# A dedicated lead-in step (segment -1) for every engine, with more of segment 0's FFN tiles and the second key and query split moved earlier

A Trainium2 kernel in raw Bass, reviewed for correctness before it was run.

## The reference

~~~python
import numpy as np
import jax
import jax.numpy as jnp
def _softmax(x, axis=-1):
    return jax.nn.softmax(x, axis=axis)
def _gelu(x):
    return jax.nn.gelu(x, approximate=True)
def _silu(x):
    return jax.nn.silu(x)
def _sigmoid(x):
    return jax.nn.sigmoid(x)
def _layernorm(x, axis=-1, eps=1e-05):
    m = jnp.mean(x, axis=axis, keepdims=True)
    v = jnp.var(x, axis=axis, keepdims=True)
    return (x - m) / jnp.sqrt(v + eps)
def _scatter_add(tgt, idx, src, axis=0):
    return tgt.at[idx].add(src)
def _segment_sum(src, seg, n):
    return jax.ops.segment_sum(src, seg, n)
kernel_name = 'mk_prb_d1_jaxref_r4_0bb327'
def setup_inputs(seed: int=0):
    np.random.seed(seed)
    _w = jnp.asarray
    def _L0_attn_setup():
        import jax, jax.numpy as jnp
        import numpy as np
        H = 16
        SEG = 512
        DIL = 8
        BLOCK_M = 64
        key = jax.random.key(seed)
        k1, k2, k3 = jax.random.split(key, 3)
        B, M, D = (2, 2048, 256)
        x = jax.random.normal(k1, (B, M, D), dtype=jnp.float32)
        Wqkv = jax.random.normal(k2, (3 * D, D), dtype=jnp.float32) * 0.02
        Wout = jax.random.normal(k3, (D, D), dtype=jnp.float32) * 0.02
        return {'x': x, 'Wqkv': Wqkv, 'Wout': Wout}
    _L0_attn_in = _L0_attn_setup()
    def _L0_ffn_setup():
        import jax, jax.numpy as jnp
        import numpy as np
        HIDDEN = 256
        INTER = 1024
        key = jax.random.key(seed)
        k1, k2, k3, k4, k5 = jax.random.split(key, 5)
        hidden_states = jax.random.normal(k1, (4, 512, HIDDEN), dtype=jnp.float32)
        W1 = jax.random.normal(k2, (HIDDEN, INTER), dtype=jnp.float32) * (1.0 / np.sqrt(HIDDEN))
        b1 = jax.random.normal(k3, (INTER,), dtype=jnp.float32) * 0.02
        W2 = jax.random.normal(k4, (INTER, HIDDEN), dtype=jnp.float32) * (1.0 / np.sqrt(INTER))
        b2 = jax.random.normal(k5, (HIDDEN,), dtype=jnp.float32) * 0.02
        return {'hidden_states': hidden_states, 'W1': W1, 'b1': b1, 'W2': W2, 'b2': b2}
    _L0_ffn_in = _L0_ffn_setup()
    _d = {'L0_attn_x': _L0_attn_in['x'], 'L0_attn_Wqkv': _L0_attn_in['Wqkv'], 'L0_attn_Wout': _L0_attn_in['Wout'], 'L0_ffn_W1': _L0_ffn_in['W1'], 'L0_ffn_b1': _L0_ffn_in['b1'], 'L0_ffn_W2': _L0_ffn_in['W2'], 'L0_ffn_b2': _L0_ffn_in['b2']}
    _x0 = _d['L0_attn_x']
    _d['L0_attn_x'] = jax.random.normal(jax.random.fold_in(jax.random.key(seed), 1), (16, 1024, 256), dtype=_x0.dtype)
    del _x0
    return _d
def reference(L0_attn_x, L0_attn_Wqkv, L0_attn_Wout, L0_ffn_W1, L0_ffn_b1, L0_ffn_W2, L0_ffn_b2):
    def _L0_attn_ref(x, Wqkv, Wout):
        import jax, jax.numpy as jnp
        import numpy as np
        H = 16
        SEG = 512
        DIL = 8
        BLOCK_M = 64
        B, M, D = x.shape
        hd = D // H
        scale = hd ** (-0.5)
        S = M // SEG
        Kn = SEG // DIL
        nb = SEG // BLOCK_M
        qkv = jnp.einsum('bmd,ed->bme', x, Wqkv).reshape(B, M, 3, H, hd)
        qkv = jnp.transpose(qkv, (2, 0, 3, 1, 4))
        q, k, v = (qkv[0] * scale, qkv[1], qkv[2])
        q4 = q.reshape(B, H, S, SEG, hd)
        k4 = k.reshape(B, H, S, SEG, hd)[:, :, :, ::DIL]
        v4 = v.reshape(B, H, S, SEG, hd)[:, :, :, ::DIL]
        scores = jnp.einsum('bhspd,bhskd->bhspk', q4, k4)
        scores = scores.reshape(B, H, S, nb, BLOCK_M, Kn)
        c = jnp.max(scores, axis=4, keepdims=True)
        w = jnp.exp(scores - c)
        den = jnp.sum(w, axis=-1) + 1e-10
        num = jnp.einsum('bhsnmk,bhskd->bhsnmd', w, v4)
        out = num / den[..., None]
        out = out.reshape(B, H, M, hd)
        out = jnp.transpose(out, (0, 2, 1, 3)).reshape(B, M, D)
        return jnp.einsum('bmd,ed->bme', out, Wout)
    def _L0_ffn_ref(hidden_states, W1, b1, W2, b2):
        import jax, jax.numpy as jnp
        import numpy as np
        HIDDEN = 256
        INTER = 1024
        h = jax.nn.relu(jnp.einsum('bsh,hi->bsi', hidden_states, W1) + b1)
        return jnp.einsum('bsi,ih->bsh', h, W2) + b2
    x = L0_attn_x
    xn = _layernorm(x, axis=-1)
    x = x + _L0_attn_ref(xn, L0_attn_Wqkv, L0_attn_Wout) + _L0_ffn_ref(xn, L0_ffn_W1, L0_ffn_b1, L0_ffn_W2, L0_ffn_b2)
    return x
_drawn_inputs = setup_inputs
def setup_inputs(seed=0):
    import zlib
    import numpy as np
    out = dict(_drawn_inputs(seed))
    spreads = {}
    factors = {'L0_attn_Wqkv': 5.357, 'L0_attn_Wout': 5.332, 'L0_ffn_b1': 4.93, 'L0_ffn_b2': 3.541}
    for name, (base, spread) in spreads.items():
        noise = np.random.default_rng([zlib.crc32(name.encode()), seed]).standard_normal(out[name].shape)
        drawn = base * np.exp(spread * noise) if base else spread * noise
        out[name] = jnp.asarray(drawn.astype(out[name].dtype))
    for name, factor in factors.items():
        out[name] = (out[name] * factor).astype(out[name].dtype)
    return out
~~~

## The kernel before

This version passed the check below.

Parts that the change does not touch are left out, as marked.

~~~python
from contextlib import ExitStack
import concourse.bass as bass
from concourse import mybir
F32 = mybir.dt.float32
F32R = mybir.dt.float32r
ALU = mybir.AluOpType
ACT = mybir.ActivationFunctionType
AX = mybir.AxisListType
P = 128
H = 16
HD = 16
SEG = 512
DIL = 8
BLOCK_M = 64
KEYS = SEG // DIL
T = SEG // P
NB = SEG // BLOCK_M
PB = P // NB
PAIRS = H // 2
PW = 2 * HD
PR = 3 * PW
QUADS = 2
D = H * HD
DH = D // P
EPS = 1e-5
GUARD = 1e-10
def ln_attention_ffn(nc, x, wq_t, wkv_t, wout_t, w1, b1, w2, b2, out):
    NSEG = x.shape[0] * x.shape[1] // SEG
    INTER = w1.shape[1]
    NH = INTER // P
    SCALE = float(HD) ** -0.5
    HBUF = 4
    LAG = 2
    EARLY = 4
    YB = 2
    PAIR_ORDER = [half * (PAIRS // 2) + j for j in range(PAIRS // 2) for half in range(DH)]
    Q_PACKED = 16 * 3
    K_PACKED = 16 * 3
    assert D == 256 and x.shape[2] == D and NSEG % 2 == 0 and NH == PAIRS and 2 * KEYS == P
    assert T == 4 and PB * NB == P
    x_rows = x.rearrange("b (s p t) d -> (b s) p t d", p=P, t=T)
    x_key_rows = x.rearrange("b (k i) d -> (b k) i d", i=DIL)[:, 0]
    out_rows = out.rearrange("b (s p t) d -> (b s) p t d", p=P, t=T)
    with ExitStack() as ctx:
        def sb(name, shape, dt):
            return ctx.enter_context(nc.sbuf_tensor(name, shape, dt))
        def sem(name):
            return ctx.enter_context(nc.semaphore(name))
# ... lines 49 to 78 left out
        k_dram = nc.dram_tensor("k_dram", [2, PAIRS // 2, PW, DH * P], F32).ap()
# ... lines 80 to 85 left out
        den_dram = nc.dram_tensor("den_dram", [P // PW, 2, QUADS, SEG], F32).ap()
        rden_dram = nc.dram_tensor("rden_dram", [P // PW, 2, QUADS, SEG], F32).ap()
# ... lines 88 to 97 left out
        def bank(name):
            return ctx.enter_context(nc.psum_tensor(name, [P, SEG], F32))
        misc_banks = ctx.enter_context(nc.psum_tensor("misc", [P, 2, SEG], F32))
        misc = [misc_banks[:, i] for i in range(2)]
        h_bank = [bank(f"h_bank{i}") for i in range(2)]
        s_banks = ctx.enter_context(nc.psum_tensor("s_banks", [P, 2, SEG], F32))
# ... lines 104 to 170 left out
        rden_ready = sem("rden_ready")
        att_ready = sem("att_ready")
        att_hi = sem("att_hi")
        att_lo = sem("att_lo")
        h_psum = sem("h_psum")
        h_ready = sem("h_ready")
        h_hi = sem("h_hi")
        h_lo = sem("h_lo")
        h_used = sem("h_used")
        y_psum = sem("y_psum")
        y_ready = sem("y_ready")
        y_stored = [sem(f"y_stored{i}") for i in range(2)]
        def lead(s):
            return isinstance(s, int) and s == -1
        def query_banks(s):
            return y_bank if isinstance(s, int) and s == -2 else h_bank
        def past(count):
            return max(count, 0) if isinstance(count, int) else count
        def iterations(eng, first_step, step):
            def fixed(s):
                step(s, s % 2, s >= 0, 0 <= s + 1 < NSEG, s + 2 < NSEG, s + 3 < NSEG)
            first_step()
            for s in range(-1, 2):
                fixed(s)
            with eng.Fori(1, NSEG // 2 - 2) as half:
                step(half * 2, 0, True, True, True, True)
                step(half * 2 + 1, 1, True, True, True, True)
            for s in range(NSEG - 4, NSEG):
                fixed(s)
        def tiles(par):
            return T + 1 - par
        def tile_steps(s, ffn):
            if isinstance(s, int) and s == -1:
                return {i: i for i in range(LAG, EARLY)}, {i: i - LAG for i in range(LAG, EARLY)}
            if isinstance(s, int) and s == 0:
# ... lines 206 to 214 left out
        def w1_half(tile, half):
            return tile[:, :, half * (INTER // 2):(half + 1) * (INTER // 2)]
        def w2_half(tile, half):
            return tile[:, half * (NH // 2):(half + 1) * (NH // 2)]
        def f32(tile):
# ... lines 220 to 222 left out
        def _(sp):
            def load_x(seg, par):
                sp.dma_start(x_raw[:, par], x_rows[seg]).then_inc(x_loaded[par], 16)
            def load_keys(seg):
                sp.dma_start(x_keys[:], x_key_rows[bass.ds(seg * KEYS, P)]).then_inc(x_keys_loaded, 16)
            def first_step():
                load_keys(0)
                load_x(0, 0)
                sp.dma_start(wkv_raw, wkv_t.rearrange("(c p) n -> p c n", p=P)).then_inc(wkv_loaded, 16)
                sp.dma_start(wq_raw, wq_t.rearrange("(c p) n -> p c n", p=P)).then_inc(wq_loaded, 16)
                sp.dma_start(w1_raw, w1.rearrange("(c p) n -> p c n", p=P)).then_inc(w1_loaded, 16)
                sp.dma_start(w2_raw, w2.rearrange("(c p) n -> p c n", p=P)).then_inc(w2_loaded, 16)
                load_x(1, 1)
                sp.dma_start(b1_cols[:], b1).then_inc(const_loaded, 16)
                sp.dma_start(b2_rows[:], b2.partition_broadcast(P)).then_inc(const_loaded, 16)
                wout_heads = wout_t.rearrange("(c j a d) n -> c a j d n", c=DH, a=2, d=HD)
                for c in range(DH):
                    for a in range(2):
                        sp.dma_start(wout_raw[a::2, c], wout_heads[c, a]).then_inc(wout_loaded, 16)
                keys_to_dram(-2)
                pack(-2, 0)
                pack_keys(-2)
                for j in range(1, PAIRS // 2):
                    pack(-2, j)
            def keys_to_dram(s):
                sp.wait_ge(k_hi, s + 3)
                sp.dma_start(k_dram[0].rearrange("j d n -> (j d) n"),
                             f32(k_part[0][:]).rearrange("p c n -> p (c n)")).then_inc(k_out, 16)
                sp.wait_ge(k_lo, s + 3)
                sp.dma_start(k_dram[1].rearrange("j d n -> (j d) n"),
                             f32(k_part[1][:]).rearrange("p c n -> p (c n)")).then_inc(k_out, 16)
            def pack_keys(s):
                sp.wait_ge(k_out, (s + 3) * 32)
                for r, part in enumerate((0, 0, 1)):
                    sp.dma_start(f32(k_pack[PW * r:PW * (r + 1)]).rearrange("d j c n -> d j (c n)"),
                                 k_dram[part].rearrange("j d n -> d j n")).then_inc(k_packed, 16)
            def pack(s, j):
                if j == 0:
                    sp.wait_ge(q_hi, (s + 3) * DH)
                    sp.wait_ge(q_lo, (s + 3) * DH)
                for r, part in enumerate((0, 1, 0)):
                    sp.dma_start(f32(q_pack[PW * r:PW * (r + 1), j::PAIRS // 2, :]),
                                 f32(q_part[part][PW * j:PW * (j + 1)])).then_inc(pair_packed[j], 16)
            def den_to_dram(s):
                sp.wait_ge(num_den_ready, (s + 1) * QUADS)
                for a in range(2):
                    sp.dma_start(den_dram[:, a], num_den[1 - a::PW, :, a]).then_inc(den_out, 16)
            def den_spread(s):
                sp.wait_ge(den_out, (s + 1) * 32)
                sp.dma_start(den[:], den_dram.rearrange("j a q (c n) -> (j a q c) n", c=P // H)).then_inc(den_in, 16)
                sp.dma_start(num_den[1::2, :, 0], num_den[1::2, :, 1]).then_inc(num_merged, 16)
            def rden_to_dram(s):
                sp.wait_ge(rden_ready, s + 1)
                sp.dma_start(rden_dram.rearrange("j a q (c n) -> (j a q c) n", c=P // H), rden[:]).then_inc(rden_out, 16)
            def rden_spread(s):
                sp.wait_ge(rden_out, (s + 1) * 16)
                for j in range(P // PW):
                    sp.dma_start(rden_rows[PW * j:PW * (j + 1)].rearrange("p q n -> p (q n)"),
                                 rden_dram[j].rearrange("a q n -> a (q n)").unsqueeze(0).to_broadcast([HD, 2, QUADS * SEG])
                                 ).then_inc(rden_rows_in, 16)
            def step(s, par, ffn, attention, norm, load):
                if ffn:
                    rden_to_dram(s)
                if load:
                    sp.wait_ge(x_b2_ready, s + 2)
                    sp.wait_ge(xn_ready, s + 2)
                    load_x(s + 3, 1 - par)
                if load and par == 1:
                    sp.wait_ge(xn_keys_ready, s + 3)
                    load_keys(s + 3)
                if ffn:
                    rden_spread(s)
                if norm:
                    keys_to_dram(s)
                    pack(s, 0)
                    pack_keys(s)
                if isinstance(s, int) and s == -1:
                    den_to_dram(s + 1)
                if norm:
                    pack(s, 1)
                if isinstance(s, int) and s == -1:
                    den_spread(s + 1)
                elif attention:
                    den_to_dram(s + 1)
                if norm:
                    pack(s, 2)
                if attention and not (isinstance(s, int) and s == -1):
                    den_spread(s + 1)
                if norm:
                    pack(s, 3)
                if ffn and attention:
                    sp.wait_ge(y_ready, (s + 1) * YB)
                    sp.dma_start(out_rows[s], y[:, par]).then_inc(y_stored[par], 16)
                if ffn and not attention:
                    for b in range(YB):
                        sp.wait_ge(y_ready, s * YB + b + 1)
                        sp.dma_start(out_rows[s][:, 2 * b:2 * b + 2], y[:, par, 2 * b:2 * b + 2]).then_inc(y_stored[par], 16)
            iterations(sp, first_step, step)
            sp.wait_ge(y_stored[0], 16 * (NSEG // 2))
            sp.wait_ge(y_stored[1], 16 * (NSEG // 2 + 1))
        @block.gpsimd
        def _(pool):
            pool.memset(minus_half[:], -0.5).then_inc(consts_made, 1)
            pool.memset(eps[:], EPS).then_inc(consts_made, 1)
            pool.memset(identity[:], 0.0).then_inc(identity_zero, 1)
            pool.wait_ge(identity_zero, 1)
            pool.affine_select(out=identity[:], in_=identity[:], compare_op=ALU.not_equal, fill=1.0,
                               base=0, pattern=[[-1, P]], channel_multiplier=1).then_inc(consts_made, 1)
            def inverse_deviation(s, par):
                pool.wait_ge(stats_ready, s + 1)
                pool.wait_ge(xn_ready, past(s))
                pool.wait_ge(consts_made, 3)
                w = tiles(par)
                pool.tensor_tensor(var_eps[:, 0:w], mean_var[:, 0:w, 1], eps[:, 0:w], ALU.add).then_inc(var_ready, 1)
                pool.wait_ge(var_ready, s + 1)
                pool.tensor_tensor(rstd[:, 0:w], var_eps[:, 0:w], minus_half[:, 0:w],
                                   ALU.pow).then_inc(rstd_ready, 1)
            def hidden_lo(s, i):
                n = s * NH + i
                pool.wait_ge(h_ready, n + 1)
# ... lines 343 to 351 left out
            def attention_lo(s, quad, par):
                pool.wait_ge(att_ready, s * QUADS + quad + 1)
                pool.wait_ge(att_hi, s * QUADS + quad + 1)
                pool.tensor_tensor(att_part[1][:, par, quad], att[:, quad], f32(att_part[0][:, par, quad]),
                                   ALU.subtract).then_inc(att_lo, 1)
            def residual(s, par):
                if isinstance(s, int) and s == -1:
                    pool.wait_ge(const_loaded, 32)
                pool.wait_ge(x_loaded[1 - par], (s + par) * 8 + 16)
                pool.wait_ge(y_ready, past(s * YB))
                pool.tensor_tensor(x_b2[:, 1 - par], x_raw[:, 1 - par],
                                   b2_rows[:].unsqueeze(1).to_broadcast([P, T, D]), ALU.add).then_inc(x_b2_ready, 1)
            def step(s, par, ffn, attention, norm, load):
                first, _ = tile_steps(s, ffn)
                for i in range(LAG, NH):
                    if i in first:
                        hidden_lo(past(s), first[i])
                    if i == (5 if isinstance(s, int) and s == 0 else 2) and attention:
                        residual(s, par)
                if attention and ffn:
                    for quad in range(QUADS):
                        attention_out(s, quad)
                    for quad in range(QUADS):
                        attention_lo(s, quad, par)
                if isinstance(s, int) and s == -1:
                    inverse_deviation(s + 3, 1 - par)
                segment, tail = tail_tiles(s, attention)
                for i in tail:
                    hidden_lo(segment, i)
                if load and not (isinstance(s, int) and s == -1):
                    inverse_deviation(s + 3, 1 - par)
            def first_step():
                inverse_deviation(0, 0)
                for half in range(2):
                    pool.wait_ge(w1_hi[half], 1)
                    pool.tensor_tensor(w1_half(w1s[1], half), w1_half(w1_raw, half), f32(w1_half(w1s[0], half)),
                                       ALU.subtract).then_inc(w1_lo[half], 1)
                pool.wait_ge(w2_hi[0], 1)
                pool.tensor_tensor(w2_half(w2s[1], 0), w2_half(w2_raw, 0), f32(w2_half(w2s[0], 0)),
                                   ALU.subtract).then_inc(w2_lo[0], 1)
                inverse_deviation(1, 1)
                for i in range(LAG):
                    hidden_lo(0, i)
            iterations(pool, first_step, step)
        @block.scalar
        def _(act):
            def weight_hi(raw, hi, loaded, count, done):
                act.wait_ge(loaded, count)
                act.copy(hi, raw).then_inc(done, 1)
            def hidden(s, i):
                n = s * NH + i
                if isinstance(n, int) and n == 0:
                    act.wait_ge(const_loaded, 32)
                act.wait_ge(h_psum, n + 1)
                act.wait_ge(h_lo, past(n - HBUF + 1))
                act.wait_ge(h_used, past(n - HBUF + 1))
                act.activation(h_part[0][:, i % HBUF], h_bank[i % 2][:], ACT.Relu,
                               bias=b1_cols[:, i:i + 1]).then_inc(h_hi, 1)
                act.activation(h_full[:, i % HBUF], h_bank[i % 2][:], ACT.Relu,
                               bias=b1_cols[:, i:i + 1]).then_inc(h_ready, 1)
            def exponential(s, n):
                pair = PAIR_ORDER[n]
                act.wait_ge(s_shifted, (s + 1) * PAIRS + n + 1)
                act.activation(w_exp[:, pair], w_exp[:, pair], ACT.Exp).then_inc(w_ready, 1)
            def attention_hi(s, quad, par):
                act.wait_ge(att_ready, s * QUADS + quad + 1)
                act.wait_ge(y_psum, past((s - 1) * YB))
                act.copy(att_part[0][:, par, quad], att[:, quad]).then_inc(att_hi, 1)
            def attention_drain(s, quad):
                n = (s + 1) * QUADS + quad + 1
                act.wait_ge(pv_psum, n)
                act.wait_ge(att_ready, past(n - QUADS))
                act.copy(num_den[:, quad], pv_banks[quad][:]).then_inc(num_den_ready, 1)
            def keys_hi(s):
                act.wait_ge(xkey_psum, s + 4)
                act.wait_ge(kv_psum, past(s + 2))
                act.copy(xkey[0][:].rearrange("p c k -> p (c k)"),
                         key_banks(s)[0][:, 0:DH * P]).then_inc(xkey_hi, 2)
            def transposed_hi(s, par):
                act.wait_ge(h_psum, past((s + 1) * NH))
                for c in range(DH):
                    act.wait_ge(xt_psum, (s + 2) * DH + c + 1)
                    act.copy(xt[0][:, par, c], misc[c][:]).then_inc(xt_hi, 1)
            def queries_hi(s, m):
                act.wait_ge(q_psum, (s + 2) * DH + m + 1)
                act.copy(q_part[0][:, m], query_banks(s)[m][:]).then_inc(q_hi, 1)
            def pair_keys_hi(s, par):
                act.wait_ge(k_ready, s + 3)
                act.copy(k_part[0][:], k_full[:, par]).then_inc(k_hi, 1)
            def first_step():
                weight_hi(wkv_raw, wkv[0][:], wkv_loaded, 16, wkv_hi)
                weight_hi(wq_raw, wq[0][:], wq_loaded, 16, wq_hi)
                keys_hi(-2)
                weight_hi(w1_half(w1_raw, 0), w1_half(w1s[0], 0), w1_loaded, 16, w1_hi[0])
                transposed_hi(-2, 0)
                weight_hi(w1_half(w1_raw, 1), w1_half(w1s[0], 1), w1_loaded, 16, w1_hi[1])
                weight_hi(w2_half(w2_raw, 0), w2_half(w2s[0], 0), w2_loaded, 16, w2_hi[0])
                queries_hi(-2, 0)
                pair_keys_hi(-2, 0)
                queries_hi(-2, 1)
                weight_hi(w2_half(w2_raw, 1), w2_half(w2s[0], 1), w2_loaded, 16, w2_hi[1])
                for i in range(LAG):
                    hidden(0, i)
                weight_hi(wout_raw, wout[0][:], wout_loaded, 64, wout_hi)
            def step(s, par, ffn, attention, norm, load):
                first, _ = tile_steps(s, ffn)
                for i in range(LAG, NH - 1):
                    if i == 4 and lead(s):
                        transposed_hi(s, par)
                    if i == 3 and norm and par == 0:
                        keys_hi(s)
                    if attention:
                        exponential(s, i - LAG)
                    if i in first:
                        hidden(past(s), first[i])
                if ffn and not attention:
                    for quad in range(QUADS):
                        attention_hi(s, quad, par)
                if norm and not lead(s):
                    transposed_hi(s, par)
                if NH - 1 in first:
                    hidden(s, NH - 1)
                if attention:
                    exponential(s, PAIRS - 3)
                if attention:
                    exponential(s, PAIRS - 2)
                if norm:
                    pair_keys_hi(s, par)
                if attention:
                    exponential(s, PAIRS - 1)
                if norm:
                    for m in range(DH):
                        queries_hi(s, m)
                if attention and ffn:
                    for quad in range(QUADS):
                        attention_hi(s, quad, par)
                if attention:
                    attention_drain(s, 0)
                if lead(s):
                    attention_drain(s, 1)
                segment, tail = tail_tiles(s, attention)
                for i in tail:
                    hidden(segment, i)
                if attention and not lead(s):
                    attention_drain(s, 1)
            iterations(act, first_step, step)
        @block.vector
        def _(dve):
            def weight_lo(raw, hi, lo, hi_made, done):
                dve.wait_ge(hi_made, 1)
                dve.tensor_tensor(lo[:], raw, f32(hi[:]), ALU.subtract).then_inc(done, 1)
            dve.memset(k_mask_t[:], 0.0).then_inc(masks_zero, 1)
            dve.memset(v[:].rearrange("p s n d -> p (s n d)"), 1.0).then_inc(masks_zero, 1)
            dve.wait_ge(masks_zero, 2)
            for b in range(2):
                rows = slice(b * KEYS, (b + 1) * KEYS)
                dve.memset(k_mask_t[rows].rearrange("p (a b d) -> p a b d", b=2, d=HD)[:, :, b, :],
                           SCALE).then_inc(masks_made, 1)
            dve.wait_ge(k_mask_psum, 1)
            dve.tensor_copy(k_mask[:], s_bank[1][:, 0:P]).then_inc(masks_made, 1)
            def statistics(s, par):
                dve.wait_ge(x_loaded[par], (s - par) * 8 + 16)
                for t in range(T):
# ... lines 515 to 518 left out
                op.then_inc(stats_part, 1)
            def mean_variance(s, par):
                for t in range(tiles(par)):
                    op = dve.bn_aggr(mean_var[:, t], stats[:, t])
                op.then_inc(stats_ready, 1)
            def statistics_done(s):
                dve.wait_ge(stats_part, s + 1)
                dve.wait_ge(var_ready, past(s))
            def normalise_keys(s):
# ... lines 528 to 530 left out
                dve.tensor_scalar(xn_keys[:], x_keys[:], mean_var[:, T, 0:1], rstd[:, T:T + 1],
                                  ALU.subtract, ALU.mult).then_inc(xn_keys_ready, 2)
            def keys_lo(s):
                dve.wait_ge(xkey_hi, s + 4)
# ... lines 535 to 558 left out
            def shift_scores(s, n):
                pair = PAIR_ORDER[n]
                ps = s_bank[n % 2].rearrange("p (t n i) -> p t n i", t=T, n=NB)
                dve.wait_ge(s_psum, (s + 1) * PAIRS + n + 1)
                dve.tensor_reduce(s_max[:, pair], ps.rearrange("p t n i -> p n t i"), AX.XY,
                                  ALU.max).then_inc(max_ready, 1)
                if n == 0:
                    dve.wait_ge(pv_psum, past((s + 1) * QUADS))
                dve.wait_ge(max_ready, (s + 1) * PAIRS + n + 1)
                top = s_max[:, pair].unsqueeze(1).unsqueeze(3).to_broadcast([P, T, NB, PB])
                dve.tensor_tensor(w_exp[:, pair].rearrange("p (t n i) -> p t n i", t=T, n=NB), ps, top,
# ... lines 570 to 589 left out
            def transposed_lo(s, par):
                for c in range(DH):
                    dve.wait_ge(xt_hi, (s + 2) * DH + c + 1)
                    dve.tensor_tensor(xt[1][:, par, c], misc[c][:], f32(xt[0][:, par, c]),
                                      ALU.subtract).then_inc(xt_lo, 1)
            def keys_projected_lo(s, par):
                dve.wait_ge(k_hi, s + 3)
                dve.tensor_tensor(k_part[1][:], k_full[:, par], f32(k_part[0][:]), ALU.subtract).then_inc(k_lo, 1)
            def queries_lo(s, m):
                dve.wait_ge(q_hi, (s + 2) * DH + m + 1)
                dve.tensor_tensor(q_part[1][:, m], query_banks(s)[m][:], f32(q_part[0][:, m]),
                                  ALU.subtract).then_inc(q_lo, 1)
            def pair_values(s, par):
                dve.wait_ge(kv_ready, s + 3)
                dve.wait_ge(pv_psum, past((s + 1) * QUADS))
                for a in range(2):
                    dve.tensor_copy(
                        v[a * KEYS:(a + 1) * KEYS, par].rearrange("p n (d a) -> p n d a", a=2)[:, :, :, a],
                        kv[par * KEYS:(par + 1) * KEYS, D:].rearrange("p (n a d) -> p n a d", a=2, d=HD)[:, :, a, :]
                    ).then_inc(v_ready, 1)
            def step(s, par, ffn, attention, norm, load):
                keys = norm and par == 0
                for n in range(PAIRS):
                    if n == 0 and keys:
                        normalise_keys(s + 2)
                    if n == 4 and keys:
                        drain_kv(s)
                    if n == 5 and keys:
                        mask_k(s)
                    if n == (4 if lead(s) else 6) and norm:
                        transposed_lo(s, par)
                    if n == 1 and lead(s):
                        dve.wait_ge(w2_lo[0], 1)
                    if attention:
                        shift_scores(s, n)
                    if n == 2 and lead(s):
                        weight_lo(w2_half(w2_raw, 1), w2_half(w2s[0], 1), w2_half(w2s[1], 1), w2_hi[1], w2_lo[1])
                    if n == 1 and norm and not lead(s):
                        normalise(s + 2, par)
                    if n == 1 and keys:
                        keys_lo(s)
                    if n == (2 if isinstance(s, int) and s == 0 else 4) and ffn:
                        invert_den(s)
                if norm:
                    keys_projected_lo(s, par)
                    for m in range(DH):
                        queries_lo(s, m)
                if load:
                    statistics(s + 3, 1 - par)
                    statistics_done(s + 3)
                if norm:
                    pair_values(s, par)
                if load:
                    mean_variance(s + 3, 1 - par)
                if isinstance(s, int) and s == -1:
                    weight_lo(wout_raw, wout[0], wout[1], wout_hi, wout_lo)
                if ffn and not attention:
                    last_attention(s, par)
                if ffn:
                    dve.wait_ge(x_b2_ready, s + 1)
                    dve.wait_ge(y_stored[par], past((s - par) * 8))
                    for b in range(YB):
                        dve.wait_ge(y_psum, s * YB + b + 1)
                        dve.tensor_tensor(y[:, par, 2 * b:2 * b + 2],
                                          y_bank[b][:].rearrange("p (t d) -> p t d", t=2),
                                          x_b2[:, par, 2 * b:2 * b + 2], ALU.add).then_inc(y_ready, 1)
            def first_step():
                statistics(0, 0)
# ... lines 658 to 662 left out
                keys_lo(-2)
                weight_lo(wq_raw, wq[0], wq[1], wq_hi, wq_lo)
                transposed_lo(-2, 0)
                drain_kv(-2)
                mask_k(-2)
                queries_lo(-2, 0)
                keys_projected_lo(-2, 0)
                queries_lo(-2, 1)
                statistics(1, 1)
                statistics_done(1)
                mean_variance(1, 1)
                pair_values(-2, 0)
                normalise(1, 1)
            iterations(dve, first_step, step)
        @block.tensor
        def _(pe):
            def three_products(ps, pairs, start, stop, alone=True):
                for c, (stationary, moving) in enumerate(pairs):
                    for n, (a, b) in enumerate(((0, 0), (0, 1), (1, 0))):
                        mm = pe.matmul(ps, stationary[a], moving[b], start=start and c == 0 and n == 0,
                                       stop=stop and c == len(pairs) - 1 and n == 2, skip_group_check=not alone)
                return mm
            def first_product(s, i, par, attention=True):
                n = s * NH + i
                if isinstance(s, int) and s == 0 and i % (NH // 2) == 0:
                    pe.wait_ge(w1_lo[i // (NH // 2)], 1)
                if isinstance(n, int) and n in (EARLY, EARLY + 1):
                    pe.wait_ge(q_lo, 2 * DH)
# ... lines 691 to 694 left out
                three_products(h_bank[i % 2][:],
                               [([w[:, c, i * P:(i + 1) * P] for w in w1s], [x_[:, par, c] for x_ in xt])
                                for c in range(DH)], True, True).then_inc(h_psum, 1)
            def second_product(s, i, tokens=range(T)):
                n = s * NH + i
                if isinstance(s, int) and s == 0 and i % (NH // 2) == 0:
                    pe.wait_ge(w2_lo[i // (NH // 2)], 1)
                if isinstance(s, int) and s == 0 and i == 0:
                    pe.wait_ge(q_lo, DH)
# ... lines 704 to 714 left out
            def output_product(s, par):
                pe.wait_ge(att_hi, (s + 1) * QUADS)
                pe.wait_ge(att_lo, (s + 1) * QUADS)
                if isinstance(s, int) and s == 0:
                    pe.wait_ge(wout_lo, 1)
                for t in range(T):
                    mm = three_products(y_bank[t // 2][:, (t % 2) * D:(t % 2 + 1) * D],
# ... lines 722 to 724 left out
                    if t % 2 == 1:
                        mm.then_inc(y_psum, 1)
            def scores(s, n):
                pair = PAIR_ORDER[n]
                if n % 2 == 0:
                    pe.wait_ge(pair_packed[n // 2], (s + 2) * Q_PACKED)
                if n == 0:
                    pe.wait_ge(num_den_ready, past((s + 1) * QUADS))
                    pe.wait_ge(k_packed, (s + 2) * K_PACKED)
                pe.wait_ge(s_shifted, past((s + 1) * PAIRS + n - 1))
                pe.matmul(s_bank[n % 2], k_pack[0:PR, pair % (PAIRS // 2), pair // (PAIRS // 2)], q_pack[0:PR, pair], start=True,
                          stop=True).then_inc(s_psum, 1)
# ... lines 737 to 757 left out
            def transpose_keys(s):
                pe.wait_ge(xn_keys_ready, s + 4)
                pe.wait_ge(num_den_ready, past((s + 1) * QUADS))
                for c in range(DH):
                    mm = pe.transpose(key_banks(s)[0][:, c * P:(c + 1) * P], xn_keys[:, c * P:(c + 1) * P], identity[:])
                mm.then_inc(xkey_psum, 2)
            def keys_values(s):
# ... lines 765 to 769 left out
                three_products(key_banks(s)[1][:], [([k[:, c] for k in xkey], [w[:, c] for w in wkv]) for c in range(DH)],
                               True, True).then_inc(kv_psum, 2)
            def transpose_k(s):
                pe.wait_ge(kv_ready, s + 4)
                for m in range(DH):
                    mm = pe.transpose(key_banks(s)[0][:, m * P:(m + 1) * P], kv[:, m * P:(m + 1) * P], identity[:])
                mm.then_inc(kt_psum, 2)
            def queries(s, par, m):
                if isinstance(s, int) and s == -2:
                    pe.wait_ge(wq_lo, 1)
                pe.wait_ge(xt_hi, (s + 3) * DH)
                pe.wait_ge(xt_lo, (s + 3) * DH)
                if isinstance(s, int) and s == -1:
                    pe.wait_ge(h_ready, EARLY)
                elif not (isinstance(s, int) and s == -2):
                    pe.wait_ge(h_ready, past(s * NH + NH - 1 + m))
                three_products(query_banks(s)[m][:], [([w[:, c, m * P:(m + 1) * P] for w in wq],
                                               [x_[:, par, c] for x_ in xt]) for c in range(DH)],
                               True, True).then_inc(q_psum, 1)
            def weighted_values_waits(s, norm):
                pe.wait_ge(v_ready, (s + 2) * 2)
                pe.wait_ge(w_ready, (s + 2) * PAIRS)
                if norm:
                    pe.wait_ge(xt_lo, (s + 3) * DH)
            def weighted_values(s, quad, par):
                for j in range(PAIRS // QUADS):
                    pair = quad * (PAIRS // QUADS) + j
# ... lines 797 to 801 left out
            def step(s, par, ffn, attention, norm, load):
                first, second = tile_steps(s, ffn)
                if attention:
                    scores(s, 0)
                    scores(s, 1)
                for i in range(LAG, NH):
                    if i == 3 and norm and par == 0:
                        transpose_keys(s)
                    if i == 5 and norm and par == 0:
                        keys_values(s)
                    if i == 6 and norm and par == 0:
                        transpose_k(s)
                    if i == (4 if lead(s) else NH - 1) and norm:
                        transpose_x(s, par)
                    if i in first:
                        first_product(past(s), first[i], par if ffn else 1 - par)
                    if attention and i > LAG:
                        scores(s, i - 1)
                    if i in second:
                        second_product(past(s), second[i])
                if ffn:
                    second_product(s, NH - 2)
                if attention:
                    scores(s, NH - 1)
                if norm:
# ... lines 827 to 830 left out
                if attention:
                    weighted_values_waits(s, norm)
                if ffn:
                    second_product(s, NH - 1, range(T - 1, T))
# ... lines 835 to 842 left out
            pe.wait_ge(consts_made, 3)
            pe.wait_ge(masks_made, 2)
            pe.transpose(s_bank[1][:, 0:P], k_mask_t[:], identity[:]).then_inc(k_mask_psum, 1)
            def first_step():
                transpose_keys(-2)
                transpose_x(-2, 0)
                keys_values(-2)
                queries(-2, 0, 0)
                transpose_k(-2)
                queries(-2, 0, 1)
                for i in range(LAG):
                    first_product(0, i, 0, False)
            iterations(pe, first_step, step)
def kernel(L0_attn_x, L0_attn_Wqkv, L0_attn_Wout, L0_ffn_W1, L0_ffn_b1, L0_ffn_W2, L0_ffn_b2):
    import numpy as np
    import concourse.bacc as bacc
    from concourse.bass_utils import run_bass_kernel_spmd
    wqkv = np.asarray(L0_attn_Wqkv)
    arrays = {
        "x": np.asarray(L0_attn_x),
        "wq_t": wqkv[:D].T,
        "wkv_t": wqkv[D:].T,
        "wout_t": np.asarray(L0_attn_Wout).T,
        "w1": np.asarray(L0_ffn_W1),
        "b1": np.asarray(L0_ffn_b1).reshape(-1, P).T,
# ... lines 868 to 872 left out
    args = [nc.dram_tensor(name, a.shape, mybir.dt.from_np(a.dtype), kind="ExternalInput").ap()
            for name, a in arrays.items()]
    out = nc.dram_tensor("out", arrays["x"].shape, F32, kind="ExternalOutput").ap()
# ... lines 876 to 879 left out
~~~

## The change

The change pulls the pipeline's lead-in iteration out of the generic `step` and writes it by hand as `lead_step` on each engine, so that start-up work can be interleaved more tightly. `EARLY` rises from 4 to 6, so all eight first-layer tiles of segment 0 are issued before step 0. Segment 1's key split moves to the end of the first step and its trip to DRAM to the start of the lead-in, its query projections move in among the last scores, and the `wout` split moves to the end of the lead-in. Explicit waits on `k_out` and `s_psum` replace orderings that the old position gave for free.

~~~diff
--- before.py
+++ after.py
@@ -30,9 +30,9 @@
     NH = INTER // P
     SCALE = float(HD) ** -0.5
     HBUF = 4
     LAG = 2
-    EARLY = 4
+    EARLY = 6
     YB = 2
     PAIR_ORDER = [half * (PAIRS // 2) + j for j in range(PAIRS // 2) for half in range(DH)]
     Q_PACKED = 16 * 3
     K_PACKED = 16 * 3
@@ -179,19 +179,18 @@
         h_used = sem("h_used")
         y_psum = sem("y_psum")
         y_ready = sem("y_ready")
         y_stored = [sem(f"y_stored{i}") for i in range(2)]
-        def lead(s):
-            return isinstance(s, int) and s == -1
         def query_banks(s):
             return y_bank if isinstance(s, int) and s == -2 else h_bank
         def past(count):
             return max(count, 0) if isinstance(count, int) else count
-        def iterations(eng, first_step, step):
+        def iterations(eng, first_step, lead_step, step):
             def fixed(s):
                 step(s, s % 2, s >= 0, 0 <= s + 1 < NSEG, s + 2 < NSEG, s + 3 < NSEG)
             first_step()
-            for s in range(-1, 2):
+            lead_step()
+            for s in range(2):
                 fixed(s)
             with eng.Fori(1, NSEG // 2 - 2) as half:
                 step(half * 2, 0, True, True, True, True)
                 step(half * 2 + 1, 1, True, True, True, True)
@@ -279,35 +278,47 @@
                 for j in range(P // PW):
                     sp.dma_start(rden_rows[PW * j:PW * (j + 1)].rearrange("p q n -> p (q n)"),
                                  rden_dram[j].rearrange("a q n -> a (q n)").unsqueeze(0).to_broadcast([HD, 2, QUADS * SEG])
                                  ).then_inc(rden_rows_in, 16)
+            def lead_step():
+                keys_to_dram(-1)
+                sp.wait_ge(x_b2_ready, 1)
+                sp.wait_ge(xn_ready, 1)
+                load_x(2, 0)
+                sp.wait_ge(xn_keys_ready, 2)
+                load_keys(2)
+                sp.wait_ge(s_psum, PAIRS)
+                pack_keys(-1)
+                pack(-1, 0)
+                den_to_dram(0)
+                pack(-1, 1)
+                den_spread(0)
+                pack(-1, 2)
+                pack(-1, 3)
             def step(s, par, ffn, attention, norm, load):
                 if ffn:
                     rden_to_dram(s)
+                if isinstance(s, int) and s == 0:
+                    rden_spread(s)
                 if load:
                     sp.wait_ge(x_b2_ready, s + 2)
                     sp.wait_ge(xn_ready, s + 2)
                     load_x(s + 3, 1 - par)
                 if load and par == 1:
                     sp.wait_ge(xn_keys_ready, s + 3)
                     load_keys(s + 3)
-                if ffn:
+                if ffn and not (isinstance(s, int) and s == 0):
                     rden_spread(s)
                 if norm:
                     keys_to_dram(s)
                     pack(s, 0)
                     pack_keys(s)
-                if isinstance(s, int) and s == -1:
-                    den_to_dram(s + 1)
-                if norm:
                     pack(s, 1)
-                if isinstance(s, int) and s == -1:
-                    den_spread(s + 1)
-                elif attention:
+                if attention:
                     den_to_dram(s + 1)
                 if norm:
                     pack(s, 2)
-                if attention and not (isinstance(s, int) and s == -1):
+                if attention:
                     den_spread(s + 1)
                 if norm:
                     pack(s, 3)
                 if ffn and attention:
@@ -316,9 +327,9 @@
                 if ffn and not attention:
                     for b in range(YB):
                         sp.wait_ge(y_ready, s * YB + b + 1)
                         sp.dma_start(out_rows[s][:, 2 * b:2 * b + 2], y[:, par, 2 * b:2 * b + 2]).then_inc(y_stored[par], 16)
-            iterations(sp, first_step, step)
+            iterations(sp, first_step, lead_step, step)
             sp.wait_ge(y_stored[0], 16 * (NSEG // 2))
             sp.wait_ge(y_stored[1], 16 * (NSEG // 2 + 1))
         @block.gpsimd
         def _(pool):
@@ -365,21 +376,19 @@
                 first, _ = tile_steps(s, ffn)
                 for i in range(LAG, NH):
                     if i in first:
                         hidden_lo(past(s), first[i])
-                    if i == (5 if isinstance(s, int) and s == 0 else 2) and attention:
+                    if i == 2 and attention:
                         residual(s, par)
                 if attention and ffn:
                     for quad in range(QUADS):
                         attention_out(s, quad)
                     for quad in range(QUADS):
                         attention_lo(s, quad, par)
-                if isinstance(s, int) and s == -1:
-                    inverse_deviation(s + 3, 1 - par)
                 segment, tail = tail_tiles(s, attention)
                 for i in tail:
                     hidden_lo(segment, i)
-                if load and not (isinstance(s, int) and s == -1):
+                if load:
                     inverse_deviation(s + 3, 1 - par)
             def first_step():
                 inverse_deviation(0, 0)
                 for half in range(2):
@@ -391,9 +400,18 @@
                                    ALU.subtract).then_inc(w2_lo[0], 1)
                 inverse_deviation(1, 1)
                 for i in range(LAG):
                     hidden_lo(0, i)
-            iterations(pool, first_step, step)
+            def lead_step():
+                hidden_lo(0, 2)
+                hidden_lo(0, 3)
+                residual(-1, 1)
+                hidden_lo(0, 4)
+                hidden_lo(0, 5)
+                inverse_deviation(2, 0)
+                hidden_lo(0, EARLY)
+                hidden_lo(0, EARLY + 1)
+            iterations(pool, first_step, lead_step, step)
         @block.scalar
         def _(act):
             def weight_hi(raw, hi, loaded, count, done):
                 act.wait_ge(loaded, count)
@@ -451,14 +469,34 @@
                 queries_hi(-2, 1)
                 weight_hi(w2_half(w2_raw, 1), w2_half(w2s[0], 1), w2_loaded, 16, w2_hi[1])
                 for i in range(LAG):
                     hidden(0, i)
+                act.wait_ge(k_out, 32)
+                pair_keys_hi(-1, 1)
+            def lead_step():
+                hidden(0, 2)
+                hidden(0, 3)
+                exponential(-1, 0)
+                exponential(-1, 1)
+                transposed_hi(-1, 1)
+                exponential(-1, 2)
+                hidden(0, 4)
+                exponential(-1, 3)
+                hidden(0, 5)
+                exponential(-1, 4)
+                exponential(-1, 5)
+                queries_hi(-1, 0)
+                exponential(-1, 6)
+                queries_hi(-1, 1)
+                exponential(-1, 7)
+                attention_drain(-1, 0)
+                attention_drain(-1, 1)
+                hidden(0, EARLY)
+                hidden(0, EARLY + 1)
                 weight_hi(wout_raw, wout[0][:], wout_loaded, 64, wout_hi)
             def step(s, par, ffn, attention, norm, load):
                 first, _ = tile_steps(s, ffn)
                 for i in range(LAG, NH - 1):
-                    if i == 4 and lead(s):
-                        transposed_hi(s, par)
                     if i == 3 and norm and par == 0:
                         keys_hi(s)
                     if attention:
                         exponential(s, i - LAG)
@@ -466,9 +504,9 @@
                         hidden(past(s), first[i])
                 if ffn and not attention:
                     for quad in range(QUADS):
                         attention_hi(s, quad, par)
-                if norm and not lead(s):
+                if norm:
                     transposed_hi(s, par)
                 if NH - 1 in first:
                     hidden(s, NH - 1)
                 if attention:
@@ -486,16 +524,14 @@
                     for quad in range(QUADS):
                         attention_hi(s, quad, par)
                 if attention:
                     attention_drain(s, 0)
-                if lead(s):
-                    attention_drain(s, 1)
                 segment, tail = tail_tiles(s, attention)
                 for i in tail:
                     hidden(segment, i)
-                if attention and not lead(s):
+                if attention:
                     attention_drain(s, 1)
-            iterations(act, first_step, step)
+            iterations(act, first_step, lead_step, step)
         @block.vector
         def _(dve):
             def weight_lo(raw, hi, lo, hi_made, done):
                 dve.wait_ge(hi_made, 1)
@@ -615,21 +651,17 @@
                     if n == 4 and keys:
                         drain_kv(s)
                     if n == 5 and keys:
                         mask_k(s)
-                    if n == (4 if lead(s) else 6) and norm:
+                    if n == 6 and norm:
                         transposed_lo(s, par)
-                    if n == 1 and lead(s):
-                        dve.wait_ge(w2_lo[0], 1)
                     if attention:
                         shift_scores(s, n)
-                    if n == 2 and lead(s):
-                        weight_lo(w2_half(w2_raw, 1), w2_half(w2s[0], 1), w2_half(w2s[1], 1), w2_hi[1], w2_lo[1])
-                    if n == 1 and norm and not lead(s):
+                    if n == 1 and norm:
                         normalise(s + 2, par)
                     if n == 1 and keys:
                         keys_lo(s)
-                    if n == (2 if isinstance(s, int) and s == 0 else 4) and ffn:
+                    if n == 2 and ffn:
                         invert_den(s)
                 if norm:
                     keys_projected_lo(s, par)
                     for m in range(DH):
@@ -640,10 +672,8 @@
                 if norm:
                     pair_values(s, par)
                 if load:
                     mean_variance(s + 3, 1 - par)
-                if isinstance(s, int) and s == -1:
-                    weight_lo(wout_raw, wout[0], wout[1], wout_hi, wout_lo)
                 if ffn and not attention:
                     last_attention(s, par)
                 if ffn:
                     dve.wait_ge(x_b2_ready, s + 1)
@@ -671,10 +701,28 @@
                 statistics(1, 1)
                 statistics_done(1)
                 mean_variance(1, 1)
                 pair_values(-2, 0)
+                weight_lo(w2_half(w2_raw, 1), w2_half(w2s[0], 1), w2_half(w2s[1], 1), w2_hi[1], w2_lo[1])
+                dve.wait_ge(k_out, 32)
+                keys_projected_lo(-1, 1)
                 normalise(1, 1)
-            iterations(dve, first_step, step)
+            def lead_step():
+                for n in range(PAIRS):
+                    if n == 1:
+                        dve.wait_ge(w2_lo[0], 1)
+                    if n == 4:
+                        transposed_lo(-1, 1)
+                    shift_scores(-1, n)
+                    if n == 6:
+                        queries_lo(-1, 0)
+                queries_lo(-1, 1)
+                statistics(2, 0)
+                statistics_done(2)
+                mean_variance(2, 0)
+                pair_values(-1, 1)
+                weight_lo(wout_raw, wout[0], wout[1], wout_hi, wout_lo)
+            iterations(dve, first_step, lead_step, step)
         @block.tensor
         def _(pe):
             def three_products(ps, pairs, start, stop, alone=True):
                 for c, (stationary, moving) in enumerate(pairs):
@@ -810,9 +858,9 @@
                     if i == 5 and norm and par == 0:
                         keys_values(s)
                     if i == 6 and norm and par == 0:
                         transpose_k(s)
-                    if i == (4 if lead(s) else NH - 1) and norm:
+                    if i == NH - 1 and norm:
                         transpose_x(s, par)
                     if i in first:
                         first_product(past(s), first[i], par if ffn else 1 - par)
                     if attention and i > LAG:
@@ -851,9 +899,34 @@
                 transpose_k(-2)
                 queries(-2, 0, 1)
                 for i in range(LAG):
                     first_product(0, i, 0, False)
-            iterations(pe, first_step, step)
+            def lead_step():
+                first_product(0, 2, 0)
+                first_product(0, 3, 0)
+                second_product(0, 0)
+                scores(-1, 0)
+                scores(-1, 1)
+                second_product(0, 1)
+                transpose_x(-1, 1)
+                scores(-1, 2)
+                first_product(0, 4, 0)
+                scores(-1, 3)
+                second_product(0, 2)
+                scores(-1, 4)
+                first_product(0, 5, 0)
+                scores(-1, 5)
+                second_product(0, 3)
+                queries(-1, 1, 0)
+                scores(-1, 6)
+                queries(-1, 1, 1)
+                scores(-1, 7)
+                weighted_values_waits(-1, True)
+                weighted_values(-1, 0, 1)
+                weighted_values(-1, 1, 1)
+                first_product(0, EARLY, 0)
+                first_product(0, EARLY + 1, 0)
+            iterations(pe, first_step, lead_step, step)
 def kernel(L0_attn_x, L0_attn_Wqkv, L0_attn_Wout, L0_ffn_W1, L0_ffn_b1, L0_ffn_W2, L0_ffn_b2):
     import numpy as np
     import concourse.bacc as bacc
     from concourse.bass_utils import run_bass_kernel_spmd
~~~

## The check

The check is the build for the chip, then a run in the instruction-level simulator with its race detector on. The run must end, and the outputs must be finite and agree with the reference within bounds. The ways it can end:

A. it passes
B. a data race: two accesses to the same memory (SBUF, PSUM or DRAM) that nothing orders, a PSUM bank conflict among them
C. a semaphore race: a wait that different increments can meet, or an increment or clear that is not ordered with a wait and can change what the wait sees
D. deadlock or hang: instructions wait on each other for ever, whether the build finds the cycle, the simulator stops, or the run times out
E. NaN or inf turns up in an output or on the way
F. wrong values: finite, but they differ from the reference by more than the check allows
G. a read of memory that was never written or still holds another tile's data, or an access out of bounds
H. the build refuses the kernel: no space, an operand or instruction that the hardware rules do not allow, or a check of the builder such as low-precision accumulation
I. the chip stops the program with an error

## The review, before the run

Moving work earlier removes orderings that the old code got from position alone. Each single-buffered staging area therefore needs a fresh check.

**k_dram (DRAM, one copy, first index is hi/lo).** `pack_keys(-2)` reads it with three DMAs that signal `k_packed`. `keys_to_dram(-1)` overwrites it.
- Before: it waited for `k_hi >= 2`, and `pair_keys_hi(-1)` came after exponentials. Those hang on `scores(-1, 0)`, which waits `k_packed >= 48`, so the reads had finished.
- Now: `pair_keys_hi(-1, 1)` ends ACT's first step behind only `act.wait_ge(k_out, 32)` and `k_ready`. `k_lo = 2` likewise needs only `k_out` and `k_hi`.
- `k_out = 32` means the first write landed. It says nothing about the reads that follow it. SP never waits on `k_packed`.
- Only the shared SP queue separates the reads from the overwrite. The Trainium skill's page "DMA: Bandwidth & Descriptors" says nothing orders DMAs across the 16 engines. The read runs `d j n` and the write `(j d) n`, so the same bytes need not fall to the same engine.

**q_part (SBUF, no parity index).** `pack(-2, 3)` reads partitions 96..127 of both parts and signals `pair_packed[3]`. Only `scores(-1, 6)` waits for that (`n // 2 = 3`).
- Before: `queries_hi(-1, m)` followed `exponential(-1, 7)`, so all four packs were done.
- Now: ACT runs `exponential(-1, 5)`, then `queries_hi(-1, 0)`, then `exponential(-1, 6)`. PE issues `queries(-1, 1, 0)` before `scores(-1, 6)`.
- The waits behind that ACT write are `q_psum >= 3`, `xt_hi`/`xt_lo >= 4`, `h_ready >= 6` and scores 0..5. They cover `pair_packed[0..2]` only.
- ACT's write of `q_part[0][:, 0]` on all 128 partitions is thus unordered against the DMA read of partitions 96..127. Queue order cannot excuse this one, because the writer is an engine.
- DVE's `queries_lo(-1, 0)` follows `shift_scores(-1, 6)` and is safe. `queries_hi(-1, 1)` follows `exponential(-1, 6)` and is safe.

Checked and found safe:
- `k_part`: ACT and DVE both wait `k_out >= 32` before overwriting. The next increments of `k_out` need `k_hi = 2`, so they cannot satisfy that wait early.
- `k_pack`: `sp.wait_ge(s_psum, PAIRS)` precedes `pack_keys(-1)`, so all eight scores have read it.
- `q_pack`: `pack(-1, 0)` follows the same wait.
- `h_bank`: queries wait `h_ready >= 6`. Tiles 6 and 7 wait `q_lo >= 4` through `n in (EARLY, EARLY + 1)`.
- `h_part` ring of 4: tiles 6 and 7 need `h_used` and `h_lo` at 3 and 4. `second_product(0, 0..3)` and `hidden_lo(0, 0..3)` come first.
- `s_bank`: `scores(-1, 6)` needs `s_shifted >= 5`, which shifts 0..4 supply.
- `x_raw` and `x_keys`: `load_x(2, 0)` and `load_keys(2)` keep their three waits.
- Staging for `w2` and `wout`: the `w2` half is split earlier than before. The DVE read of `wout_raw` still closes the lead-in and waits `wout_hi`.
- Deadlock: Pool's `inverse_deviation(2, 0)` needs `stats_ready >= 3`, which needs only `load_x(2, 0)`, `load_keys(2)` and earlier DVE work. ACT's late `wout` copy does not depend on the DVE tail from `statistics(2, 0)` on. `invert_den` at `n == 2` needs only work of the previous step.
- Step 0 with `EARLY = 6` should leave second products 4..7. The `tile_steps` body is partly hidden, so this carries a small residual risk.
- Shapes, dtypes and arithmetic are unchanged. In simulated time both pairs may well fall in the right order, so values would probably still be correct. A happens-before detector still flags them.

Least trust: the early overwrite of staging buffers in the lead-in, namely `keys_to_dram(-1)` over `k_dram` and `queries_hi(-1, 0)` over `q_part[0]`.

Chances: A 7%, B 86%, C 2%, D 3%, E 0.3%, F 1%, G 0.3%, H 0.3%, I 0.1%.
Forecast: B.

## The result

The version failed with a data race.

~~~text
RaceCondition: Single-core race (core 0)
WRITE(k_dram) without proper synchronization with prior op READ(k_dram) that updates k_packed to 32, but this WRITE only waited on k_packed >= 0. Both are SDMA packets (numbered per (queue, engine) ring, over the whole run, in the order their producers registered them): prior is packets on HWDGE queue of SP (qSPDynamicHW) engines 0,1,2,3,4,5,6,7,8,9,10,11,12,13,14,15 (#19 on engine 0); current is packets on HWDGE queue of SP (qSPDynamicHW) engines 0,1,2,3,4,5,6,7,8,9,10,11,12,13,14,15 (#30 on engine 0): the two DMAs spray these bytes over their engines differently (or the simulator does not kn [cut]
Prior Instruction I-76 :  SP DMACopy out=[dt.float32@k_pack_set+32768:[[1024, 32], [256, 4], [1, 256]]] in=[dt.float32@k_dram_set:[[256, 32], [8192, 4], [1, 256]]] queue=qSPDynamicHW mode=Copy oob_is_err=True cce_op=AluOpType.bypass single_packet=False ant_dge_precooked=True  update:S[k_packed]+=16
Current Instruction I-88 :  SP DMACopy wait:S[k_hi]>=2 out=[dt.float32@k_dram_set:[[256, 128], [1, 256]]] in=[dt.float32@k_hi_set:[[256, 128], [1, 256]]] queue=qSPDynamicHW mode=Copy oob_is_err=True cce_op=AluOpType.bypass single_packet=False ant_dge_precooked=True  update:S[k_out]+=16
~~~

## The repair

A later version passed the same check. Against the failing version:

~~~diff
--- before.py
+++ after.py
@@ -274,18 +274,19 @@
                 sp.wait_ge(rden_ready, s + 1)
                 sp.dma_start(rden_dram.rearrange("j a q (c n) -> (j a q c) n", c=P // H), rden[:]).then_inc(rden_out, 16)
             def rden_spread(s):
                 sp.wait_ge(rden_out, (s + 1) * 16)
                 for j in range(P // PW):
                     sp.dma_start(rden_rows[PW * j:PW * (j + 1)].rearrange("p q n -> p (q n)"),
                                  rden_dram[j].rearrange("a q n -> a (q n)").unsqueeze(0).to_broadcast([HD, 2, QUADS * SEG])
                                  ).then_inc(rden_rows_in, 16)
             def lead_step():
+                sp.wait_ge(k_packed, K_PACKED)
                 keys_to_dram(-1)
                 sp.wait_ge(x_b2_ready, 1)
                 sp.wait_ge(xn_ready, 1)
                 load_x(2, 0)
                 sp.wait_ge(xn_keys_ready, 2)
                 load_keys(2)
                 sp.wait_ge(s_psum, PAIRS)
                 pack_keys(-1)
                 pack(-1, 0)
@@ -478,18 +479,19 @@
                 exponential(-1, 0)
                 exponential(-1, 1)
                 transposed_hi(-1, 1)
                 exponential(-1, 2)
                 hidden(0, 4)
                 exponential(-1, 3)
                 hidden(0, 5)
                 exponential(-1, 4)
                 exponential(-1, 5)
+                act.wait_ge(pair_packed[3], Q_PACKED)
                 queries_hi(-1, 0)
                 exponential(-1, 6)
                 queries_hi(-1, 1)
                 exponential(-1, 7)
                 attention_drain(-1, 0)
                 attention_drain(-1, 1)
                 hidden(0, EARLY)
                 hidden(0, EARLY + 1)
                 weight_hi(wout_raw, wout[0][:], wout_loaded, 64, wout_hi)
~~~

## Which parts matter

Each of these was run through the same check:

- only the part of the repair at lines 283 to 283 (from `keys_to_dram(-1)`) of the failing version: failed with a data race ("RaceCondition: Single-core race (core 0) / WRITE(q_hi) without proper synchronization with prior op READ(q_hi) that updates pair_packed3 to 48, but this WRITE only waited on pair_packed3 >= 0. The prior op is SDMA packets on HWDGE queue of SP (qSPDynamicHW) engines 0,1,2,3,4,5,6,7,8,9,10,11,12,13,14,15 (#29 on engine 0). / Prior Instruction I-86 :  SP DMACopy out=[dt.float32@q_pack_set+263680:[[4096, 32], [2048, 2], [1, 512]]] in=[dt.float32@q_hi_set+98304:[[1024, 32], [512, 2], [1, 512]]] queue=qSPDynamicHW mode=Copy oob_is_err=True cce_op=AluOpType.byp")
- only the part of the repair at lines 487 to 487 (from `queries_hi(-1, 0)`) of the failing version: failed with a data race, as before

## Why

**The race reported.** `k_dram` is a single DRAM staging area with two parts, hi and lo, and no copy per segment. In `first_step`, SP issues `keys_to_dram(-2)`, `pack(-2, 0)`, `pack_keys(-2)` and `pack(-2, 1..3)`. The new `lead_step` then opens with `keys_to_dram(-1)`, which overwrites both parts.

The tool's instructions can be placed by their operands:
- The prior one writes `k_pack_set+32768` at 1024 elements per partition, so it starts at partition 32. It reads `k_dram_set` at offset 0, which is part 0. That is the `r = 1` trip of `pack_keys(-2)`, and it takes `k_packed` from 16 to 32.
- The current one waits `k_hi >= 2` and writes part 0 from `k_hi_set`. That is the first DMA of `keys_to_dram(-1)`, since `s + 3 = 2`.

**Why nothing orders them.** The old `pair_keys_hi(-1, ...)` followed `exponential(-1, 6)` on ACT. That exponential hangs on the scores, and `scores(-1, 0)` waits `k_packed >= 48`. So `k_hi >= 2` used to imply that all three reads were done.

The new `pair_keys_hi(-1, 1)` closes ACT's first step behind `act.wait_ge(k_out, 32)` and `k_ready`. `k_out = 32` means the earlier writes to `k_dram` landed, which happens before the reads are issued. That wait protects `k_part` but says nothing about the reads. SP has no wait on `k_packed`, hence "only waited on k_packed >= 0". The shared queue does not help: the tool's reason is that the two DMAs spray the bytes differently over their engines, with an alternative about what the simulator knows that is cut off.

**A second race stood behind it.** With only the `k_packed` wait added, the run failed on `q_hi`. The read there has source `q_hi_set+98304` at 1024 elements per partition, so partitions 96 to 127. Its destination `q_pack_set+263680` at 4096 elements per partition starts at partition 64, pair slot 3. That is the `r = 2` trip of `pack(-2, 3)`, which takes `pair_packed[3]` to 48.

The message is cut before it shows the writer; by the code it is `queries_hi(-1, 0)`, the first ACT write of `q_part[0]` in the lead-in. It now stands before `exponential(-1, 6)`, and PE issues `queries(-1, 1, 0)` before `scores(-1, 6)`, the first scores to wait on `pair_packed[3]`. The exponentials before it cover only `pair_packed[0..2]`.

**The repair.** Both added lines are needed; either one alone still fails with a data race.
- `sp.wait_ge(k_packed, K_PACKED)` waits for 48, the full count of three DMAs. It covers both overwrites, because the count is 48 only when the two reads of part 0 and the `r = 2` read of part 1 have all finished.
- `act.wait_ge(pair_packed[3], Q_PACKED)` waits for all three DMAs of `pack(-2, 3)`. Later packs cannot supply that count, since `pack(-1, 0)` waits `q_hi >= 4`, which needs this very ACT write and the next one.

Both are real completion waits, so they cure the fault and do not merely quiet the checker. The repair leaves `EARLY = 6`, the `k_out` and `s_psum` waits, the DVE order and the move of `invert_den` as they were, so none of these had to change. `queries_lo(-1, 0)` needed nothing, because it follows `shift_scores(-1, 6)`.

**Not settled.** The tool names the `r = 1` read and not the `r = 0` read, and its text is cut. The run with only the ACT wait is reported merely as "as before". No run shows whether any value would have been wrong.

## On a chip

Both races could do harm on a chip: the page "DMA: Bandwidth & Descriptors" of the Trainium skill says that nothing orders DMAs across the 16 engines, so segment 1's keys could replace segment 0's before a lagging engine has read them, and for `q_part` not even a shared queue stands between ACT's write and the DMA's read. How often the timing would allow it is not shown.

## The review in hindsight

The review was right, and named both races that the runs later confirmed. The deciding step was to ask what each new wait proves: "`k_out = 32` means the first write landed. It says nothing about the reads that follow it." It paired that with "SP never waits on `k_packed`" and with the old chain through `scores(-1, 0)`.

For `q_part` it listed the waits behind `queries_hi(-1, 0)` and found they "cover `pair_packed[0..2]` only", because `scores(-1, 6)` is where `n // 2 = 3`. It also cleared `queries_lo(-1, 0)` and `queries_hi(-1, 1)`, and the repaired version passed with no new wait placed directly on either.

Its remark that values "would probably still be correct" is not tested by any run.

## What to carry to other kernels

When work on a single-copy staging buffer is moved earlier, write down which old waits covered its last readers through a chain, and check each against the new position. A semaphore that says the buffer was filled does not say it was read; an overwrite by an engine, by a DMA on another queue, or by one that spreads the bytes differently over the engines must be ordered after the full completion of every DMA that reads it. Two DMAs on one queue are not ordered by that queue when their bytes are spread differently over the engines, and then a shared queue or issuing engine is no substitute for a completion wait. After closing one such race, look for the next: here a second one was reported only once the first was gone.
